# A change to a kernel

A Trainium2 kernel in raw Bass. Each change is traced through the code before it is run; then its result is given, and at the end why.

## The reference

~~~python
import numpy as np
import jax
import jax.numpy as jnp
def _softmax(x, axis=-1):
    return jax.nn.softmax(x, axis=axis)
def _gelu(x):
    return jax.nn.gelu(x, approximate=True)
def _silu(x):
    return jax.nn.silu(x)
def _sigmoid(x):
    return jax.nn.sigmoid(x)
def _layernorm(x, axis=-1, eps=1e-05):
    m = jnp.mean(x, axis=axis, keepdims=True)
    v = jnp.var(x, axis=axis, keepdims=True)
    return (x - m) / jnp.sqrt(v + eps)
def _scatter_add(tgt, idx, src, axis=0):
    return tgt.at[idx].add(src)
def _segment_sum(src, seg, n):
    return jax.ops.segment_sum(src, seg, n)
kernel_name = 'mk_adj_resnorm_d1_adj_r2_49085e'
def setup_inputs(seed: int=0):
    np.random.seed(seed)
    _w = jnp.asarray
    def _rec_inputs():
        import jax
        import jax.numpy as jnp
        _gk = jax.random.key(seed)
        x = -0.0006008 + 1.001 * jax.random.normal(jax.random.fold_in(_gk, 1), (8192, 128), jnp.float32)
        _a = jax.random.bernoulli(jax.random.fold_in(_gk, 2), 0.000976562, (8192, 8192))
        _a = jnp.logical_or(_a, jnp.eye(8192, dtype=bool))
        _af = _a.astype(jnp.float32)
        _af = _af * jax.random.uniform(jax.random.fold_in(_gk, 3), (8192, 8192), jnp.float32, 0.05, 1)
        adj = _af
        return (x, adj)
    x, adj = _rec_inputs()
    def _L0_gnn_setup():
        import jax, jax.numpy as jnp
        import numpy as np
        N = 5000
        F = 128
        key = jax.random.key(seed)
        k1, k2 = jax.random.split(key)
        x = jax.random.normal(k1, (N, F), dtype=jnp.float32)
        A = jax.random.uniform(k2, (N, N), dtype=jnp.float32)
        W = jnp.ones((F,), dtype=jnp.float32)
        return {'input': x, 'A': A, 'W': W}
    _L0_gnn_all = _L0_gnn_setup()
    _L0_gnn_in = {k: v for k, v in _L0_gnn_all.items() if k in ('W',)}
    del _L0_gnn_all
    return {'x': x, 'adj': adj, 'L0_gnn_W': _L0_gnn_in['W']}
def reference(x, adj, L0_gnn_W):
    import jax
    import jax.numpy as jnp
    def _L0_gnn_ref(input, A, W):
        import jax, jax.numpy as jnp
        import numpy as np
        N = 5000
        F = 128
        hidden = input * W
        return A @ hidden
    x = _layernorm(x + _L0_gnn_ref(x, adj, L0_gnn_W), axis=-1)
    return x
_drawn_inputs = setup_inputs
def setup_inputs(seed=0):
    import zlib
    import numpy as np
    out = dict(_drawn_inputs(seed))
    spreads = {'L0_gnn_W': (1.0, 0.2)}
    factors = {}
    for name, (base, spread) in spreads.items():
        noise = np.random.default_rng([zlib.crc32(name.encode()), seed]).standard_normal(out[name].shape)
        drawn = base * np.exp(spread * noise) if base else spread * noise
        out[name] = jnp.asarray(drawn.astype(out[name].dtype))
    for name, factor in factors.items():
        out[name] = (out[name] * factor).astype(out[name].dtype)
    return out
~~~

## The kernel

This version passes the check below.

~~~python
from contextlib import ExitStack
import concourse.bass as bass
from concourse import mybir
F32 = mybir.dt.float32
F32R = mybir.dt.float32r
ALU = mybir.AluOpType
ACT = mybir.ActivationFunctionType
P = 128
ROWS = 512
CHUNKS = 4
EPS = 1e-5
LINE = 2048
RAW = 6
HI = 3
LO = 3
XSEMS = 4
BANKS = 7
FIRST = 6
FINE = 4
HALVED = 8
APART = 10
WARM = 6
COPY_AFTER = 2
TURN_AFTER = 2
STATS_AFTER = 4
ROOT_AFTER = 6
NORM_AFTER = 7
STORE_AFTER = 16
def tile_at(t, tpg):
    if t < FIRST * tpg:
        return t % FIRST, t // FIRST
    return t // tpg, t % tpg
def resnorm_program(nc, x, head, adj, w, ident, out):
    _, NC, F = x.shape
    TILES = FINE + adj.shape[0]
    TPG = NC // CHUNKS
    GROUPS = TILES // TPG
    BLOCKS = ROWS // P
    assert F == P and GROUPS * ROWS == NC * P
    assert FINE <= min(FIRST, RAW) and FINE + HALVED == 2 * RAW and FIRST < BANKS
    def last_tile(g):
        return FIRST * (TPG - 1) + g if g < FIRST else (g + 1) * TPG - 1
    def epilogue_from(g):
        if g == 0:
            return last_tile(FIRST - 1)
        return max(last_tile(g), epilogue_from(g - 1) + APART)
    def epilogue_of(t, after):
        return [g for g in range(GROUPS - 1) if epilogue_from(g) + after == t]
    def pieces(t):
        n = CHUNKS if t < FINE else 2 if t < FINE + HALVED else 1
        return [slice(i * CHUNKS // n, (i + 1) * CHUNKS // n) for i in range(n)]
    def made(t, i=None):
        before = sum(len(pieces(u)) for u in range(min(t, FINE + HALVED))) + max(t - FINE - HALVED, 0)
        return before + (len(pieces(t)) if i is None else i + 1)
    with ExitStack() as ctx:
        def sb(name, shape, dt=F32, align=LINE):
            return ctx.enter_context(nc.sbuf_tensor(name, shape, dt, align_bytes=align))
        def sem(name):
            return ctx.enter_context(nc.semaphore(name))
        x_sb = sb("x_sb", [P, NC, F])
        x_hi = sb("x_hi", [P, NC, F], F32R)
        x_lo = sb("x_lo", [P, NC, F], F32R)
        raw = sb("raw", [P, RAW, CHUNKS, ROWS])
        a_hi = sb("a_hi", [P, HI, CHUNKS, ROWS], F32R)
        a_lo = sb("a_lo", [P, LO, CHUNKS, ROWS], F32R)
        yT = sb("yT", [P, ROWS])
        z = sb("z", [P, BLOCKS, F])
        o_sb = sb("o_sb", [P, BLOCKS, F])
        ident_sb = sb("ident_sb", [P, P])
        w_sb = sb("w_sb", [P, 1], align=32)
        stats = sb("stats", [P, BLOCKS, 6], align=32)
        mean = sb("mean", [P, BLOCKS], align=32)
        gap = sb("gap", [P, BLOCKS], align=32)
        within = sb("within", [P, BLOCKS], align=32)
        var = sb("var", [P, BLOCKS], align=32)
        root = sb("root", [P, BLOCKS], align=32)
        rstd0 = sb("rstd0", [P, BLOCKS], align=32)
        newton = sb("newton", [P, BLOCKS], align=32)
        rstd = sb("rstd", [P, BLOCKS], align=32)
        sums = ctx.enter_context(nc.psum_tensor("sums", [P, BANKS, ROWS], F32))
        turned = ctx.enter_context(nc.psum_tensor("turned", [P, BLOCKS, F], F32))
        consts_loaded = sem("consts_loaded")
        x_loaded = [sem(f"x_loaded{i}") for i in range(XSEMS)]
        first_loaded = [[sem(f"first_loaded{t}_{c}") for c in range(CHUNKS)] for t in range(FINE)]
        half_loaded = [[sem(f"half_loaded{s}_{h}") for h in range(2)] for s in range(RAW)]
        tile_loaded = [sem(f"tile_loaded{s}") for s in range(RAW)]
        first_x_loaded = sem("first_x_loaded")
        zeros_made = sem("zeros_made")
        x_hi_made = sem("x_hi_made")
        x_lo_made = sem("x_lo_made")
        hi_made = sem("hi_made")
        lo_made = sem("lo_made")
        tile_used = sem("tile_used")
        sums_copied = sem("sums_copied")
        sums_turned = sem("sums_turned")
        vec_step = sem("vec_step")
        var_made = sem("var_made")
        root_made = sem("root_made")
        rows_made = sem("rows_made")
        rows_stored = sem("rows_stored")
        CONSTS = 2 * 16
        STATS_STEPS = 1 + BLOCKS + 6
        VEC_STEPS = STATS_STEPS + 4
        def piece_landed(t, i):
            if t < FINE:
                return first_loaded[t][i], 16
            if t < FINE + HALVED:
                return half_loaded[t % RAW][i], 16 * (1 if t < FINE + RAW else 2)
            return tile_loaded[t % RAW], 16 * (t // RAW - 1)
        block = ctx.enter_context(nc.Block())
        @block.sync
        def _(sp):
            def load_x(k):
                if k >= XSEMS:
                    sp.wait_ge(x_hi_made, k - XSEMS + 2)
                cs = slice(k * CHUNKS + (1 if k == 0 else 0), (k + 1) * CHUNKS)
                sp.dma_start(x_sb[:, cs], x[:, cs]).then_inc(x_loaded[k % XSEMS], 16)
            def load(t):
                if t >= RAW:
                    sp.wait_ge(lo_made, made(t - RAW))
                for i, cs in enumerate(pieces(t)):
                    landed, _ = piece_landed(t, i)
                    if t >= FINE:
                        sp.dma_start(raw[:, t % RAW, cs], adj[t - FINE, :, cs]).then_inc(landed, 16)
                    elif (t, i) != (0, 0):
                        sp.dma_start(raw[:, t, i], head[t, i]).then_inc(landed, 16)
            def store(g, b0=0, b1=BLOCKS):
                sp.wait_ge(rows_made, g * BLOCKS + b1)
                sp.dma_start(out[g, :, b0:b1], o_sb[:, b0:b1]).then_inc(rows_stored, 16)
            sp.dma_start(x_sb[:, 0], x[:, 0]).then_inc(first_x_loaded, 16)
            for t in range(TILES):
                g, k = tile_at(t, TPG)
                if g == 0:
                    load_x(k)
                load(t)
                if t == 2 * FIRST:
                    sp.dma_start(w_sb[:, :], w).then_inc(consts_loaded, 16)
                    sp.dma_start(ident_sb[:, :], ident).then_inc(consts_loaded, 16)
                for done in epilogue_of(t, STORE_AFTER):
                    store(done)
            for done in range(GROUPS - 1):
                if epilogue_from(done) + STORE_AFTER >= TILES:
                    store(done)
            store(GROUPS - 1, 0, BLOCKS // 2)
            store(GROUPS - 1, BLOCKS // 2, BLOCKS)
            sp.wait_ge(rows_stored, 16 * (GROUPS + 1))
        @block.scalar
        def _(act):
            def split_x(k):
                cs = slice(k * CHUNKS + (1 if k == 0 else 0), (k + 1) * CHUNKS)
                act.wait_ge(x_loaded[k % XSEMS], 16 * (k // XSEMS + 1))
                act.activation(x_hi[:, cs], x_sb[:, cs], ACT.Copy).then_inc(x_hi_made, 1)
            def split_tile(t):
                if t >= HI:
                    act.wait_ge(tile_used, t - HI + 1)
                for i, cs in enumerate(pieces(t)):
                    landed, count = piece_landed(t, i)
                    act.wait_ge(landed, count)
                    act.activation(a_hi[:, t % HI, cs], raw[:, t % RAW, cs], ACT.Copy).then_inc(hi_made, 1)
                    if (t, i) == (0, 0):
                        split_x(0)
            def copy_sums(g):
                act.wait_ge(tile_used, last_tile(g) + 1)
                if g:
                    act.wait_ge(sums_turned, g)
                else:
                    act.wait_ge(consts_loaded, CONSTS)
                act.activation(yT[:, :], sums[:, g % BANKS], ACT.Copy, scale=w_sb[:, 0:1])\
                   .then_inc(sums_copied, 1)
            def take_root(g):
                act.wait_ge(var_made, g + 1)
                act.activation(root[:, :], var[:, :], ACT.Sqrt).then_inc(root_made, 1)
            act.dma_start(raw[:, 0, 0], head[0, 0]).then_inc(first_loaded[0][0], 16)
            act.activation(root[0:1, 0:1], nc.const_aps.tensor(1.0, (1, 1), F32), ACT.Sqrt)
            act.wait_ge(first_x_loaded, 16)
            act.activation(x_hi[:, 0], x_sb[:, 0], ACT.Copy).then_inc(x_hi_made, 1)
            for t in range(TILES):
                g, k = tile_at(t, TPG)
                if g == 0 and k > 0:
                    split_x(k)
                split_tile(t)
                for done in epilogue_of(t, COPY_AFTER):
                    copy_sums(done)
                for done in epilogue_of(t, ROOT_AFTER):
                    take_root(done)
            copy_sums(GROUPS - 1)
            take_root(GROUPS - 1)
        @block.gpsimd
        def _(pool):
            for k in range(TPG):
                cs = slice(k * CHUNKS, (k + 1) * CHUNKS)
                pool.wait_ge(x_hi_made, k + 2)
                if k == TPG - 1:
                    pool.wait_ge(tile_used, 1)
                pool.tensor_tensor(x_lo[:, cs], x_sb[:, cs], x_hi[:, cs].bitcast(F32),
                                   ALU.subtract).then_inc(x_lo_made, 1)
        @block.vector
        def _(vec):
            def split_tile(t):
                if t >= LO:
                    vec.wait_ge(tile_used, t - LO + 1)
                for i, cs in enumerate(pieces(t)):
                    vec.wait_ge(hi_made, made(t, i))
                    vec.tensor_tensor(a_lo[:, t % LO, cs], raw[:, t % RAW, cs],
                                      a_hi[:, t % HI, cs].bitcast(F32), ALU.subtract).then_inc(lo_made, 1)
            def residual(g):
                done = g * VEC_STEPS
                vec.wait_ge(sums_turned, g + 1)
                vec.tensor_tensor(z[:, :, :], turned[:, :, :], x_sb[:, g * BLOCKS:(g + 1) * BLOCKS],
                                  ALU.add).then_inc(vec_step, 1)
                vec.wait_ge(vec_step, done + 1)
                for b in range(BLOCKS // 2):
                    vec.bn_stats(stats[:, b], z[:, b]).then_inc(vec_step, 1)
            def variance(g):
                done = g * VEC_STEPS
                for b in range(BLOCKS // 2, BLOCKS):
                    vec.bn_stats(stats[:, b], z[:, b]).then_inc(vec_step, 1)
                vec.wait_ge(vec_step, done + (1 + BLOCKS))
                vec.tensor_tensor(mean[:, :], stats[:, :, 1], stats[:, :, 4], ALU.add).then_inc(vec_step, 1)
                vec.tensor_tensor(gap[:, :], stats[:, :, 1], stats[:, :, 4], ALU.subtract).then_inc(vec_step, 1)
                vec.tensor_tensor(within[:, :], stats[:, :, 2], stats[:, :, 5], ALU.add).then_inc(vec_step, 1)
                vec.wait_ge(vec_step, done + (4 + BLOCKS))
                vec.tensor_scalar(mean[:, :], mean[:, :], 0.5, None, ALU.mult).then_inc(vec_step, 1)
                vec.tensor_tensor(gap[:, :], gap[:, :], gap[:, :], ALU.mult).then_inc(vec_step, 1)
                vec.tensor_scalar(within[:, :], within[:, :], 1.0 / F, EPS, ALU.mult, ALU.add)\
                   .then_inc(vec_step, 1)
                vec.wait_ge(vec_step, done + (7 + BLOCKS))
                vec.scalar_tensor_tensor(out=var[:, :], in0=gap[:, :], scalar=0.25, in1=within[:, :],
                                         op0=ALU.mult, op1=ALU.add).then_inc(var_made, 1)
            def factor(g):
                done = g * VEC_STEPS + STATS_STEPS
                vec.wait_ge(root_made, g + 1)
                vec.reciprocal(rstd0[:, :], root[:, :]).then_inc(vec_step, 1)
                vec.wait_ge(vec_step, done + 1)
                vec.scalar_tensor_tensor(out=newton[:, :], in0=rstd0[:, :], scalar=-0.5, in1=rstd0[:, :],
                                         op0=ALU.mult, op1=ALU.mult).then_inc(vec_step, 1)
                vec.wait_ge(vec_step, done + 2)
                vec.tensor_tensor(newton[:, :], newton[:, :], var[:, :], ALU.mult).then_inc(vec_step, 1)
                vec.wait_ge(vec_step, done + 3)
                vec.scalar_tensor_tensor(out=rstd[:, :], in0=newton[:, :], scalar=1.5, in1=rstd0[:, :],
                                         op0=ALU.add, op1=ALU.mult).then_inc(vec_step, 1)
            def rows(g):
                vec.wait_ge(vec_step, (g + 1) * VEC_STEPS)
                if g:
                    vec.wait_ge(rows_stored, 16 * g)
                for b in range(BLOCKS):
                    vec.tensor_scalar(o_sb[:, b], z[:, b], mean[:, b:b + 1], rstd[:, b:b + 1],
                                      ALU.subtract, ALU.mult).then_inc(rows_made, 1)
            vec.memset(x_lo[:, NC - CHUNKS:].bitcast(F32), 0.0).then_inc(zeros_made, 1)
            for t in range(TILES):
                split_tile(t)
                for done in epilogue_of(t, STATS_AFTER):
                    residual(done)
                for done in epilogue_of(t, STATS_AFTER + 1):
                    variance(done)
                for done in epilogue_of(t, NORM_AFTER):
                    factor(done)
                for done in epilogue_of(t, NORM_AFTER + 1):
                    rows(done)
            residual(GROUPS - 1)
            variance(GROUPS - 1)
            factor(GROUPS - 1)
            rows(GROUPS - 1)
        @block.tensor
        def _(pe):
            def products(t):
                g, k = tile_at(t, TPG)
                bank = g % BANKS
                if g == 0 and k > 0:
                    pe.wait_ge(x_hi_made, k + 2)
                if k == 0 and g >= BANKS:
                    pe.wait_ge(sums_copied, g - BANKS + 1)
                def high(chunks):
                    for c in range(chunks.start, chunks.stop):
                        pe.matmul(sums[:, bank], x_hi[:, k * CHUNKS + c], a_hi[:, t % HI, c],
                                  start=(k == 0 and c == 0), stop=False)
                def low(chunks):
                    for c in range(chunks.start, chunks.stop):
                        mm = pe.matmul(sums[:, bank], x_hi[:, k * CHUNKS + c], a_lo[:, t % LO, c],
                                       start=False, stop=(k == TPG - 1 and c == CHUNKS - 1))
                    return mm
                def rest_of_x():
                    if g == 0:
                        pe.wait_ge(x_lo_made, k + 1)
                    for c in range(CHUNKS):
                        mm = pe.matmul(sums[:, bank], x_lo[:, k * CHUNKS + c], a_hi[:, t % HI, c],
                                       start=False, stop=False)
                    return mm
                if t < FINE:
                    for i, cs in enumerate(pieces(t)):
                        if t == 0 and i < 2:
                            pe.wait_ge(x_hi_made, i + 1)
                        pe.wait_ge(hi_made, made(t, i))
                        high(cs)
                        pe.wait_ge(lo_made, made(t, i))
                        low(cs)
                    mm = rest_of_x()
                else:
                    for i, cs in enumerate(pieces(t)):
                        pe.wait_ge(hi_made, made(t, i))
                        high(cs)
                    rest_of_x()
                    for i, cs in enumerate(pieces(t)):
                        pe.wait_ge(lo_made, made(t, i))
                        mm = low(cs)
                mm.then_inc(tile_used, 1)
            def turn(g):
                pe.wait_ge(sums_copied, g + 1)
                if g == 0:
                    pe.wait_ge(consts_loaded, CONSTS)
                else:
                    pe.wait_ge(vec_step, (g - 1) * VEC_STEPS + 1)
                for b in range(BLOCKS):
                    mm = pe.transpose(turned[:, b], yT[:, b * P:(b + 1) * P], ident_sb[:, :])
                mm.then_inc(sums_turned, 1)
            pe.wait_ge(zeros_made, 1)
            for _ in range(WARM):
                pe.matmul(sums[:, BANKS - 1], x_lo[:, NC - 1], x_lo[:, NC - CHUNKS:], start=True, stop=True)
            for t in range(TILES):
                products(t)
                for done in epilogue_of(t, TURN_AFTER):
                    turn(done)
            turn(GROUPS - 1)
def kernel(x, adj, L0_gnn_W):
    import numpy as np
    import concourse.bacc as bacc
    from concourse.bass_utils import run_bass_kernel_spmd
    n, f = x.shape
    groups, chunks = n // ROWS, n // P
    tiles = chunks // CHUNKS
    adj_t = np.asarray(adj).reshape(groups, ROWS, tiles, CHUNKS, P).transpose(0, 2, 4, 3, 1)
    order = [tile_at(t, tiles) for t in range(groups * tiles)]
    arrays = {
        "x_l": np.ascontiguousarray(np.asarray(x).reshape(chunks, P, f).transpose(1, 0, 2)),
        "head_l": np.stack([adj_t[g, k].transpose(1, 0, 2) for g, k in order[:FINE]]),
        "adj_l": np.stack([adj_t[g, k] for g, k in order[FINE:]]),
        "w_l": np.asarray(L0_gnn_W).reshape(f, 1),
        "ident_l": np.eye(P, dtype=np.float32),
    }
    nc = bacc.Bacc("TRN2", target_bir_lowering=False, num_devices=1)
    aps = [nc.dram_tensor(name, a.shape, F32, kind="ExternalInput").ap() for name, a in arrays.items()]
    out = nc.dram_tensor("out_l", [groups, P, ROWS // P, f], F32, kind="ExternalOutput").ap()
    resnorm_program(nc, *aps, out)
    r = run_bass_kernel_spmd(nc, [arrays], core_ids=[0])
    return r.results[0]["out_l"].transpose(0, 2, 1, 3).reshape(n, f)
~~~

## The check

Each version is built for the chip and then run in the instruction-level simulator with its race detector on. The run must end, and the outputs must be finite and agree with the reference within bounds. A version can fail by a data race, a semaphore race, a deadlock, NaN or inf, wrong values, a read of memory that it has not written, or a refusal by the build. The simulator fills memory that was never written with NaN and refuses most reads of bytes that still belong to an earlier tile.

## Change 1, to the kernel above

~~~diff
--- before.py
+++ after.py
@@ -13,29 +13,38 @@
 RAW = 6
 HI = 3
 LO = 3
-XSEMS = 4
+XRING = 4
+RESID = 2
+ZRING = 2
+SQUARE = 32
 BANKS = 7
 FIRST = 6
 FINE = 4
 HALVED = 8
 APART = 10
 WARM = 6
-COPY_AFTER = 2
-TURN_AFTER = 2
-STATS_AFTER = 4
-ROOT_AFTER = 6
-NORM_AFTER = 7
-STORE_AFTER = 16
+TURN_AFTER = 3
+SUM_AFTER = 4
+SPLIT_SUM_AFTER = 5
+MEAN_AFTER = 8
+SQUARE_AFTER = 10
+SQUARES_SUM_AFTER = 11
+SPLIT_SQUARES_AFTER = 12
+VAR_AFTER = 15
+ROOT_AFTER = 16
+FACTOR_AFTER = 17
+STORE_AFTER = 19
 def tile_at(t, tpg):
     if t < FIRST * tpg:
         return t % FIRST, t // FIRST
     return t // tpg, t % tpg
-def resnorm_program(nc, x, head, adj, w, ident, out):
+def resnorm_program(nc, x, xT, head, adj, w, ident, quarter, out):
     _, NC, F = x.shape
     TILES = FINE + adj.shape[0]
     TPG = NC // CHUNKS
     GROUPS = TILES // TPG
     BLOCKS = ROWS // P
+    STRIPS = ROWS // SQUARE
     assert F == P and GROUPS * ROWS == NC * P
     assert FINE <= min(FIRST, RAW) and FINE + HALVED == 2 * RAW and FIRST < BANKS
     def last_tile(g):
@@ -57,17 +66,35 @@
             return ctx.enter_context(nc.sbuf_tensor(name, shape, dt, align_bytes=align))
         def sem(name):
             return ctx.enter_context(nc.semaphore(name))
-        x_sb = sb("x_sb", [P, NC, F])
+        x_sb = sb("x_sb", [P, XRING, CHUNKS, F])
         x_hi = sb("x_hi", [P, NC, F], F32R)
         x_lo = sb("x_lo", [P, NC, F], F32R)
         raw = sb("raw", [P, RAW, CHUNKS, ROWS])
         a_hi = sb("a_hi", [P, HI, CHUNKS, ROWS], F32R)
         a_lo = sb("a_lo", [P, LO, CHUNKS, ROWS], F32R)
+        x_res = sb("x_res", [P, RESID, ROWS])
+        zT = sb("zT", [P, ROWS])
+        zs = sb("zs", [P, ZRING, STRIPS, SQUARE])
+        squares = sb("squares", [P, STRIPS, SQUARE])
+        rows = sb("rows", [P, STRIPS, SQUARE])
         yT = sb("yT", [P, ROWS])
         z = sb("z", [P, BLOCKS, F])
         o_sb = sb("o_sb", [P, BLOCKS, F])
+        quarter_sb = sb("quarter_sb", [P, P])
+        quarter_r = sb("quarter_r", [P, P], F32R)
         ident_sb = sb("ident_sb", [P, P])
         w_sb = sb("w_sb", [P, 1], align=32)
+        eps = sb("eps", [P, 1], align=32)
+        sum_z = sb("sum_z", [P, STRIPS], align=64)
+        sum_parts = sb("sum_parts", [P, 2, STRIPS], F32R, align=128)
+        mean_z = sb("mean_z", [P, STRIPS], align=64)
+        sum_sq = sb("sum_sq", [P, STRIPS], align=64)
+        sq_parts = sb("sq_parts", [P, 2, STRIPS], F32R, align=128)
+        var_z = sb("var_z", [P, STRIPS], align=64)
+        root_z = sb("root_z", [P, STRIPS], align=64)
+        rstd0_z = sb("rstd0_z", [P, STRIPS], align=64)
+        newton_z = sb("newton_z", [P, STRIPS], align=64)
+        rstd_z = sb("rstd_z", [P, STRIPS], align=64)
         stats = sb("stats", [P, BLOCKS, 6], align=32)
         mean = sb("mean", [P, BLOCKS], align=32)
         gap = sb("gap", [P, BLOCKS], align=32)
@@ -80,7 +107,10 @@
         sums = ctx.enter_context(nc.psum_tensor("sums", [P, BANKS, ROWS], F32))
         turned = ctx.enter_context(nc.psum_tensor("turned", [P, BLOCKS, F], F32))
         consts_loaded = sem("consts_loaded")
-        x_loaded = [sem(f"x_loaded{i}") for i in range(XSEMS)]
+        quarter_made = sem("quarter_made")
+        eps_made = sem("eps_made")
+        x_loaded = [sem(f"x_loaded{i}") for i in range(XRING)]
+        res_loaded = [sem(f"res_loaded{i}") for i in range(RESID)]
         first_loaded = [[sem(f"first_loaded{t}_{c}") for c in range(CHUNKS)] for t in range(FINE)]
         half_loaded = [[sem(f"half_loaded{s}_{h}") for h in range(2)] for s in range(RAW)]
         tile_loaded = [sem(f"tile_loaded{s}") for s in range(RAW)]
@@ -91,6 +121,23 @@
         hi_made = sem("hi_made")
         lo_made = sem("lo_made")
         tile_used = sem("tile_used")
+        zT_made = sem("zT_made")
+        z_turned = sem("z_turned")
+        sum_made = sem("sum_made")
+        sum_hi_made = sem("sum_hi_made")
+        sum_lo_made = sem("sum_lo_made")
+        sums_spread = sem("sums_spread")
+        mean_made = sem("mean_made")
+        z_centred = sem("z_centred")
+        squared = sem("squared")
+        sum_sq_made = sem("sum_sq_made")
+        sq_hi_made = sem("sq_hi_made")
+        sq_lo_made = sem("sq_lo_made")
+        squares_spread = sem("squares_spread")
+        var_z_made = sem("var_z_made")
+        root_z_made = sem("root_z_made")
+        rstd_step = sem("rstd_step")
+        strips_made = sem("strips_made")
         sums_copied = sem("sums_copied")
         sums_turned = sem("sums_turned")
         vec_step = sem("vec_step")
@@ -98,7 +145,7 @@
         root_made = sem("root_made")
         rows_made = sem("rows_made")
         rows_stored = sem("rows_stored")
-        CONSTS = 2 * 16
+        CONSTS = 3 * 16
         STATS_STEPS = 1 + BLOCKS + 6
         VEC_STEPS = STATS_STEPS + 4
         def piece_landed(t, i):
@@ -111,10 +158,11 @@
         @block.sync
         def _(sp):
             def load_x(k):
-                if k >= XSEMS:
-                    sp.wait_ge(x_hi_made, k - XSEMS + 2)
-                cs = slice(k * CHUNKS + (1 if k == 0 else 0), (k + 1) * CHUNKS)
-                sp.dma_start(x_sb[:, cs], x[:, cs]).then_inc(x_loaded[k % XSEMS], 16)
+                if k >= XRING:
+                    sp.wait_ge(x_lo_made, k - XRING + 1)
+                c0 = 1 if k == 0 else 0
+                sp.dma_start(x_sb[:, k % XRING, c0:], x[:, k * CHUNKS + c0:(k + 1) * CHUNKS])\
+                  .then_inc(x_loaded[k % XRING], 16)
             def load(t):
                 if t >= RAW:
                     sp.wait_ge(lo_made, made(t - RAW))
@@ -124,10 +172,17 @@
                         sp.dma_start(raw[:, t % RAW, cs], adj[t - FINE, :, cs]).then_inc(landed, 16)
                     elif (t, i) != (0, 0):
                         sp.dma_start(raw[:, t, i], head[t, i]).then_inc(landed, 16)
-            def store(g, b0=0, b1=BLOCKS):
-                sp.wait_ge(rows_made, g * BLOCKS + b1)
-                sp.dma_start(out[g, :, b0:b1], o_sb[:, b0:b1]).then_inc(rows_stored, 16)
-            sp.dma_start(x_sb[:, 0], x[:, 0]).then_inc(first_x_loaded, 16)
+            def load_residual(g):
+                if g >= RESID:
+                    sp.wait_ge(zT_made, g - RESID + 1)
+                sp.dma_start(x_res[:, g % RESID], xT[g]).then_inc(res_loaded[g % RESID], 16)
+            def store(g):
+                sp.wait_ge(strips_made, g + 1)
+                sp.dma_start(out[g], rows[:, :, :]).then_inc(rows_stored, 16)
+            def store_last(b0, b1):
+                sp.wait_ge(rows_made, b1)
+                sp.dma_start(out[GROUPS - 1, :, b0 * F:b1 * F], o_sb[:, b0:b1]).then_inc(rows_stored, 16)
+            sp.dma_start(x_sb[:, 0, 0], x[:, 0]).then_inc(first_x_loaded, 16)
             for t in range(TILES):
                 g, k = tile_at(t, TPG)
                 if g == 0:
@@ -136,20 +191,24 @@
                 if t == 2 * FIRST:
                     sp.dma_start(w_sb[:, :], w).then_inc(consts_loaded, 16)
                     sp.dma_start(ident_sb[:, :], ident).then_inc(consts_loaded, 16)
+                    sp.dma_start(quarter_sb[:, :], quarter).then_inc(consts_loaded, 16)
+                for soon in epilogue_of(t, 0):
+                    load_residual(soon)
                 for done in epilogue_of(t, STORE_AFTER):
                     store(done)
             for done in range(GROUPS - 1):
                 if epilogue_from(done) + STORE_AFTER >= TILES:
                     store(done)
-            store(GROUPS - 1, 0, BLOCKS // 2)
-            store(GROUPS - 1, BLOCKS // 2, BLOCKS)
+            store_last(0, BLOCKS // 2)
+            store_last(BLOCKS // 2, BLOCKS)
             sp.wait_ge(rows_stored, 16 * (GROUPS + 1))
         @block.scalar
         def _(act):
             def split_x(k):
-                cs = slice(k * CHUNKS + (1 if k == 0 else 0), (k + 1) * CHUNKS)
-                act.wait_ge(x_loaded[k % XSEMS], 16 * (k // XSEMS + 1))
-                act.activation(x_hi[:, cs], x_sb[:, cs], ACT.Copy).then_inc(x_hi_made, 1)
+                c0 = 1 if k == 0 else 0
+                act.wait_ge(x_loaded[k % XRING], 16 * (k // XRING + 1))
+                act.activation(x_hi[:, k * CHUNKS + c0:(k + 1) * CHUNKS], x_sb[:, k % XRING, c0:], ACT.Copy)\
+                   .then_inc(x_hi_made, 1)
             def split_tile(t):
                 if t >= HI:
                     act.wait_ge(tile_used, t - HI + 1)
@@ -159,41 +218,85 @@
                     act.activation(a_hi[:, t % HI, cs], raw[:, t % RAW, cs], ACT.Copy).then_inc(hi_made, 1)
                     if (t, i) == (0, 0):
                         split_x(0)
-            def copy_sums(g):
-                act.wait_ge(tile_used, last_tile(g) + 1)
-                if g:
-                    act.wait_ge(sums_turned, g)
-                else:
-                    act.wait_ge(consts_loaded, CONSTS)
-                act.activation(yT[:, :], sums[:, g % BANKS], ACT.Copy, scale=w_sb[:, 0:1])\
+            def make_quarter():
+                act.wait_ge(consts_loaded, CONSTS)
+                act.activation(quarter_r[:, :], quarter_sb[:, :], ACT.Copy).then_inc(quarter_made, 1)
+            def high_of_sums(g):
+                act.wait_ge(sum_made, g + 1)
+                if g:
+                    act.wait_ge(sums_spread, g)
+                act.activation(sum_parts[:, 0], sum_z[:, :], ACT.Copy).then_inc(sum_hi_made, 1)
+            def square(g):
+                act.wait_ge(z_centred, g + 1)
+                if g:
+                    act.wait_ge(sum_sq_made, g)
+                act.activation(squares[:, :, :], zs[:, g % ZRING], ACT.Square).then_inc(squared, 1)
+            def high_of_squares(g):
+                act.wait_ge(sum_sq_made, g + 1)
+                if g:
+                    act.wait_ge(squares_spread, g)
+                act.activation(sq_parts[:, 0], sum_sq[:, :], ACT.Copy).then_inc(sq_hi_made, 1)
+            def take_root(g):
+                act.wait_ge(var_z_made, g + 1)
+                if g:
+                    act.wait_ge(rstd_step, 4 * g)
+                act.activation(root_z[:, :], var_z[:, :], ACT.Sqrt).then_inc(root_z_made, 1)
+            def copy_last_sums():
+                act.wait_ge(tile_used, TILES)
+                act.activation(yT[:, :], sums[:, (GROUPS - 1) % BANKS], ACT.Copy, scale=w_sb[:, 0:1])\
                    .then_inc(sums_copied, 1)
-            def take_root(g):
-                act.wait_ge(var_made, g + 1)
+            def take_last_root():
+                act.wait_ge(var_made, 1)
                 act.activation(root[:, :], var[:, :], ACT.Sqrt).then_inc(root_made, 1)
             act.dma_start(raw[:, 0, 0], head[0, 0]).then_inc(first_loaded[0][0], 16)
             act.activation(root[0:1, 0:1], nc.const_aps.tensor(1.0, (1, 1), F32), ACT.Sqrt)
             act.wait_ge(first_x_loaded, 16)
-            act.activation(x_hi[:, 0], x_sb[:, 0], ACT.Copy).then_inc(x_hi_made, 1)
+            act.activation(x_hi[:, 0], x_sb[:, 0, 0], ACT.Copy).then_inc(x_hi_made, 1)
             for t in range(TILES):
                 g, k = tile_at(t, TPG)
                 if g == 0 and k > 0:
                     split_x(k)
                 split_tile(t)
-                for done in epilogue_of(t, COPY_AFTER):
-                    copy_sums(done)
+                if t == 4 * FIRST:
+                    make_quarter()
+                for done in epilogue_of(t, SPLIT_SUM_AFTER):
+                    high_of_sums(done)
+                for done in epilogue_of(t, SQUARE_AFTER):
+                    square(done)
+                for done in epilogue_of(t, SPLIT_SQUARES_AFTER):
+                    high_of_squares(done)
                 for done in epilogue_of(t, ROOT_AFTER):
                     take_root(done)
-            copy_sums(GROUPS - 1)
-            take_root(GROUPS - 1)
+            copy_last_sums()
+            take_last_root()
         @block.gpsimd
         def _(pool):
-            for k in range(TPG):
+            def low_of_x(k):
                 cs = slice(k * CHUNKS, (k + 1) * CHUNKS)
                 pool.wait_ge(x_hi_made, k + 2)
                 if k == TPG - 1:
                     pool.wait_ge(tile_used, 1)
-                pool.tensor_tensor(x_lo[:, cs], x_sb[:, cs], x_hi[:, cs].bitcast(F32),
+                pool.tensor_tensor(x_lo[:, cs], x_sb[:, k % XRING], x_hi[:, cs].bitcast(F32),
                                    ALU.subtract).then_inc(x_lo_made, 1)
+            def centre(g):
+                pool.wait_ge(mean_made, g + 1)
+                pool.tensor_tensor(zs[:, g % ZRING], zs[:, g % ZRING],
+                                   mean_z[:, :].unsqueeze(2).to_broadcast([P, STRIPS, SQUARE]),
+                                   ALU.subtract).then_inc(z_centred, 1)
+            def scale(g):
+                pool.wait_ge(rstd_step, 4 * (g + 1))
+                if g:
+                    pool.wait_ge(rows_stored, 16 * g)
+                pool.tensor_tensor(rows[:, :, :], zs[:, g % ZRING],
+                                   rstd_z[:, :].unsqueeze(2).to_broadcast([P, STRIPS, SQUARE]),
+                                   ALU.mult).then_inc(strips_made, 1)
+            for k in range(TPG):
+                low_of_x(k)
+            for t in range(TILES + FACTOR_AFTER):
+                for done in epilogue_of(t, MEAN_AFTER):
+                    centre(done)
+                for done in epilogue_of(t, FACTOR_AFTER):
+                    scale(done)
         @block.vector
         def _(vec):
             def split_tile(t):
@@ -203,64 +306,110 @@
                     vec.wait_ge(hi_made, made(t, i))
                     vec.tensor_tensor(a_lo[:, t % LO, cs], raw[:, t % RAW, cs],
                                       a_hi[:, t % HI, cs].bitcast(F32), ALU.subtract).then_inc(lo_made, 1)
-            def residual(g):
-                done = g * VEC_STEPS
-                vec.wait_ge(sums_turned, g + 1)
-                vec.tensor_tensor(z[:, :, :], turned[:, :, :], x_sb[:, g * BLOCKS:(g + 1) * BLOCKS],
+            def turn(g):
+                vec.wait_ge(tile_used, last_tile(g) + 1)
+                vec.wait_ge(res_loaded[g % RESID], 16 * (g // RESID + 1))
+                if g == 0:
+                    vec.wait_ge(consts_loaded, CONSTS)
+                vec.scalar_tensor_tensor(out=zT[:, :], in0=sums[:, g % BANKS], scalar=w_sb[:, 0:1],
+                                         in1=x_res[:, g % RESID], op0=ALU.mult, op1=ALU.add)\
+                   .then_inc(zT_made, 1)
+                vec.wait_ge(zT_made, g + 1)
+                if g >= ZRING:
+                    vec.wait_ge(strips_made, g - ZRING + 1)
+                vec.transpose(zs[:, g % ZRING].rearrange("p a b -> p (a b)"), zT[:, :]).then_inc(z_turned, 1)
+            def sum_up(g):
+                vec.wait_ge(z_turned, g + 1)
+                vec.reduce_sum(sum_z[:, :], zs[:, g % ZRING], axis=mybir.AxisListType.X).then_inc(sum_made, 1)
+            def low_of_sums(g):
+                vec.wait_ge(sum_hi_made, g + 1)
+                vec.tensor_tensor(sum_parts[:, 1], sum_z[:, :], sum_parts[:, 0].bitcast(F32), ALU.subtract)\
+                   .then_inc(sum_lo_made, 1)
+            def mean_of(g):
+                vec.wait_ge(sums_spread, g + 1)
+                vec.tensor_tensor(mean_z[:, :], turned[:, 0, 0:STRIPS], turned[:, 0, STRIPS:2 * STRIPS], ALU.add)\
+                   .then_inc(mean_made, 1)
+            def sum_squares(g):
+                vec.wait_ge(squared, g + 1)
+                vec.reduce_sum(sum_sq[:, :], squares[:, :, :], axis=mybir.AxisListType.X)\
+                   .then_inc(sum_sq_made, 1)
+            def low_of_squares(g):
+                vec.wait_ge(sq_hi_made, g + 1)
+                vec.tensor_tensor(sq_parts[:, 1], sum_sq[:, :], sq_parts[:, 0].bitcast(F32), ALU.subtract)\
+                   .then_inc(sq_lo_made, 1)
+            def variance(g):
+                vec.wait_ge(squares_spread, g + 1)
+                vec.scalar_tensor_tensor(out=var_z[:, :], in0=turned[:, 0, 2 * STRIPS:3 * STRIPS], scalar=eps[:, 0:1],
+                                         in1=turned[:, 0, 3 * STRIPS:4 * STRIPS], op0=ALU.add, op1=ALU.add).then_inc(var_z_made, 1)
+            def factor(g):
+                vec.wait_ge(root_z_made, g + 1)
+                vec.reciprocal(rstd0_z[:, :], root_z[:, :]).then_inc(rstd_step, 1)
+                vec.wait_ge(rstd_step, 4 * g + 1)
+                vec.scalar_tensor_tensor(out=newton_z[:, :], in0=rstd0_z[:, :], scalar=-0.5, in1=rstd0_z[:, :],
+                                         op0=ALU.mult, op1=ALU.mult).then_inc(rstd_step, 1)
+                vec.wait_ge(rstd_step, 4 * g + 2)
+                vec.tensor_tensor(newton_z[:, :], newton_z[:, :], var_z[:, :], ALU.mult).then_inc(rstd_step, 1)
+                vec.wait_ge(rstd_step, 4 * g + 3)
+                if g:
+                    vec.wait_ge(strips_made, g)
+                vec.scalar_tensor_tensor(out=rstd_z[:, :], in0=newton_z[:, :], scalar=1.5, in1=rstd0_z[:, :],
+                                         op0=ALU.add, op1=ALU.mult).then_inc(rstd_step, 1)
+            def last_rows():
+                vec.wait_ge(sums_turned, 1)
+                vec.tensor_tensor(z[:, :, :], turned[:, :, :], x_sb[:, (TPG - 1) % XRING],
                                   ALU.add).then_inc(vec_step, 1)
-                vec.wait_ge(vec_step, done + 1)
-                for b in range(BLOCKS // 2):
+                vec.wait_ge(vec_step, 1)
+                for b in range(BLOCKS):
                     vec.bn_stats(stats[:, b], z[:, b]).then_inc(vec_step, 1)
-            def variance(g):
-                done = g * VEC_STEPS
-                for b in range(BLOCKS // 2, BLOCKS):
-                    vec.bn_stats(stats[:, b], z[:, b]).then_inc(vec_step, 1)
-                vec.wait_ge(vec_step, done + (1 + BLOCKS))
+                vec.wait_ge(vec_step, 1 + BLOCKS)
                 vec.tensor_tensor(mean[:, :], stats[:, :, 1], stats[:, :, 4], ALU.add).then_inc(vec_step, 1)
                 vec.tensor_tensor(gap[:, :], stats[:, :, 1], stats[:, :, 4], ALU.subtract).then_inc(vec_step, 1)
                 vec.tensor_tensor(within[:, :], stats[:, :, 2], stats[:, :, 5], ALU.add).then_inc(vec_step, 1)
-                vec.wait_ge(vec_step, done + (4 + BLOCKS))
+                vec.wait_ge(vec_step, 4 + BLOCKS)
                 vec.tensor_scalar(mean[:, :], mean[:, :], 0.5, None, ALU.mult).then_inc(vec_step, 1)
                 vec.tensor_tensor(gap[:, :], gap[:, :], gap[:, :], ALU.mult).then_inc(vec_step, 1)
                 vec.tensor_scalar(within[:, :], within[:, :], 1.0 / F, EPS, ALU.mult, ALU.add)\
                    .then_inc(vec_step, 1)
-                vec.wait_ge(vec_step, done + (7 + BLOCKS))
+                vec.wait_ge(vec_step, 7 + BLOCKS)
                 vec.scalar_tensor_tensor(out=var[:, :], in0=gap[:, :], scalar=0.25, in1=within[:, :],
                                          op0=ALU.mult, op1=ALU.add).then_inc(var_made, 1)
-            def factor(g):
-                done = g * VEC_STEPS + STATS_STEPS
-                vec.wait_ge(root_made, g + 1)
+                vec.wait_ge(root_made, 1)
                 vec.reciprocal(rstd0[:, :], root[:, :]).then_inc(vec_step, 1)
-                vec.wait_ge(vec_step, done + 1)
+                vec.wait_ge(vec_step, STATS_STEPS + 1)
                 vec.scalar_tensor_tensor(out=newton[:, :], in0=rstd0[:, :], scalar=-0.5, in1=rstd0[:, :],
                                          op0=ALU.mult, op1=ALU.mult).then_inc(vec_step, 1)
-                vec.wait_ge(vec_step, done + 2)
+                vec.wait_ge(vec_step, STATS_STEPS + 2)
                 vec.tensor_tensor(newton[:, :], newton[:, :], var[:, :], ALU.mult).then_inc(vec_step, 1)
-                vec.wait_ge(vec_step, done + 3)
+                vec.wait_ge(vec_step, STATS_STEPS + 3)
                 vec.scalar_tensor_tensor(out=rstd[:, :], in0=newton[:, :], scalar=1.5, in1=rstd0[:, :],
                                          op0=ALU.add, op1=ALU.mult).then_inc(vec_step, 1)
-            def rows(g):
-                vec.wait_ge(vec_step, (g + 1) * VEC_STEPS)
-                if g:
-                    vec.wait_ge(rows_stored, 16 * g)
+                vec.wait_ge(vec_step, VEC_STEPS)
                 for b in range(BLOCKS):
                     vec.tensor_scalar(o_sb[:, b], z[:, b], mean[:, b:b + 1], rstd[:, b:b + 1],
                                       ALU.subtract, ALU.mult).then_inc(rows_made, 1)
+            vec.memset(eps[:, :], EPS).then_inc(eps_made, 1)
+            vec.wait_ge(eps_made, 1)
             vec.memset(x_lo[:, NC - CHUNKS:].bitcast(F32), 0.0).then_inc(zeros_made, 1)
-            for t in range(TILES):
-                split_tile(t)
-                for done in epilogue_of(t, STATS_AFTER):
-                    residual(done)
-                for done in epilogue_of(t, STATS_AFTER + 1):
+            for t in range(TILES + FACTOR_AFTER):
+                if t < TILES:
+                    split_tile(t)
+                for done in epilogue_of(t, TURN_AFTER):
+                    turn(done)
+                for done in epilogue_of(t, SUM_AFTER):
+                    sum_up(done)
+                for done in epilogue_of(t, SPLIT_SUM_AFTER):
+                    low_of_sums(done)
+                for done in epilogue_of(t, MEAN_AFTER):
+                    mean_of(done)
+                for done in epilogue_of(t, SQUARES_SUM_AFTER):
+                    sum_squares(done)
+                for done in epilogue_of(t, SPLIT_SQUARES_AFTER):
+                    low_of_squares(done)
+                for done in epilogue_of(t, VAR_AFTER):
                     variance(done)
-                for done in epilogue_of(t, NORM_AFTER):
+                for done in epilogue_of(t, FACTOR_AFTER):
                     factor(done)
-                for done in epilogue_of(t, NORM_AFTER + 1):
-                    rows(done)
-            residual(GROUPS - 1)
-            variance(GROUPS - 1)
-            factor(GROUPS - 1)
-            rows(GROUPS - 1)
+            last_rows()
         @block.tensor
         def _(pe):
             def products(t):
@@ -269,7 +418,7 @@
                 if g == 0 and k > 0:
                     pe.wait_ge(x_hi_made, k + 2)
                 if k == 0 and g >= BANKS:
-                    pe.wait_ge(sums_copied, g - BANKS + 1)
+                    pe.wait_ge(zT_made, g - BANKS + 1)
                 def high(chunks):
                     for c in range(chunks.start, chunks.stop):
                         pe.matmul(sums[:, bank], x_hi[:, k * CHUNKS + c], a_hi[:, t % HI, c],
@@ -304,12 +453,26 @@
                         pe.wait_ge(lo_made, made(t, i))
                         mm = low(cs)
                 mm.then_inc(tile_used, 1)
-            def turn(g):
-                pe.wait_ge(sums_copied, g + 1)
+            def spread_sums(g):
                 if g == 0:
-                    pe.wait_ge(consts_loaded, CONSTS)
-                else:
-                    pe.wait_ge(vec_step, (g - 1) * VEC_STEPS + 1)
+                    pe.wait_ge(quarter_made, 1)
+                pe.wait_ge(sum_hi_made, g + 1)
+                pe.wait_ge(sum_lo_made, g + 1)
+                if g:
+                    pe.wait_ge(mean_made, g)
+                pe.matmul(turned[:, 0, 0:2 * STRIPS], quarter_r[:, :], sum_parts[:, :, :], start=True, stop=True)\
+                  .then_inc(sums_spread, 1)
+            def spread_squares(g):
+                pe.wait_ge(sq_hi_made, g + 1)
+                pe.wait_ge(sq_lo_made, g + 1)
+                if g:
+                    pe.wait_ge(var_z_made, g)
+                pe.matmul(turned[:, 0, 2 * STRIPS:4 * STRIPS], quarter_r[:, :], sq_parts[:, :, :], start=True, stop=True)\
+                  .then_inc(squares_spread, 1)
+            def turn_last():
+                pe.wait_ge(sums_copied, 1)
+                pe.wait_ge(consts_loaded, CONSTS)
+                pe.wait_ge(var_z_made, GROUPS - 1)
                 for b in range(BLOCKS):
                     mm = pe.transpose(turned[:, b], yT[:, b * P:(b + 1) * P], ident_sb[:, :])
                 mm.then_inc(sums_turned, 1)
@@ -318,9 +481,11 @@
                 pe.matmul(sums[:, BANKS - 1], x_lo[:, NC - 1], x_lo[:, NC - CHUNKS:], start=True, stop=True)
             for t in range(TILES):
                 products(t)
-                for done in epilogue_of(t, TURN_AFTER):
-                    turn(done)
-            turn(GROUPS - 1)
+                for done in epilogue_of(t, SPLIT_SUM_AFTER):
+                    spread_sums(done)
+                for done in epilogue_of(t, SPLIT_SQUARES_AFTER):
+                    spread_squares(done)
+            turn_last()
 def kernel(x, adj, L0_gnn_W):
     import numpy as np
     import concourse.bacc as bacc
@@ -332,14 +497,19 @@
     order = [tile_at(t, tiles) for t in range(groups * tiles)]
     arrays = {
         "x_l": np.ascontiguousarray(np.asarray(x).reshape(chunks, P, f).transpose(1, 0, 2)),
+        "xT_l": np.ascontiguousarray(np.asarray(x).reshape(groups, ROWS, f)[:-1].transpose(0, 2, 1)),
         "head_l": np.stack([adj_t[g, k].transpose(1, 0, 2) for g, k in order[:FINE]]),
         "adj_l": np.stack([adj_t[g, k] for g, k in order[FINE:]]),
         "w_l": np.asarray(L0_gnn_W).reshape(f, 1),
         "ident_l": np.eye(P, dtype=np.float32),
+        "quarter_l": np.tile(np.eye(SQUARE, dtype=np.float32) / f, (P // SQUARE, P // SQUARE)),
     }
     nc = bacc.Bacc("TRN2", target_bir_lowering=False, num_devices=1)
     aps = [nc.dram_tensor(name, a.shape, F32, kind="ExternalInput").ap() for name, a in arrays.items()]
-    out = nc.dram_tensor("out_l", [groups, P, ROWS // P, f], F32, kind="ExternalOutput").ap()
+    out = nc.dram_tensor("out_l", [groups, P, ROWS], F32, kind="ExternalOutput").ap()
     resnorm_program(nc, *aps, out)
     r = run_bass_kernel_spmd(nc, [arrays], core_ids=[0])
-    return r.results[0]["out_l"].transpose(0, 2, 1, 3).reshape(n, f)
+    out_l = r.results[0]["out_l"]
+    strips = out_l[:-1].reshape(groups - 1, f // SQUARE, SQUARE, ROWS // SQUARE, SQUARE)
+    last = out_l[-1].reshape(P, ROWS // P, f).transpose(1, 0, 2).reshape(ROWS, f)
+    return np.concatenate([strips.transpose(0, 3, 2, 1, 4).reshape(n - ROWS, f), last])
~~~

### Trace

1. The diff, hunk by hunk.
- Constants: `XRING = 4`, `RESID = 2`, `ZRING = 2`, `SQUARE = 32`, and new `*_AFTER` offsets.
- SBUF: `x_sb` becomes a ring of 4 tiles. `x_res`, `zT`, `zs`, `squares`, `rows`, the quarter matrices and the `*_z` statistics are new. PSUM keeps `sums` (7 banks) and `turned` (1 bank).
- Semaphores: one per new stage; `CONSTS` becomes 48.
- sync: ring reuse waits on `x_lo_made`; `load_residual`, `store` and `store_last` are new or changed.
- scalar: `make_quarter`, `high_of_sums`, `square`, `high_of_squares`, `take_root`.
- gpsimd: `centre` and `scale`.
- vector: `turn` through `factor`, then `last_rows`.
- tensor: `spread_sums` and `spread_squares` write `turned[:, 0, 0:32]` and `turned[:, 0, 32:64]`; then `turn_last`.
- Host: `xT_l`, `quarter_l`, and a new output layout.

2. Numbers. NC=64, TPG=16, GROUPS=16, TILES=256, STRIPS=16. `last_tile(g)` is 90+g below 6, then 16g+15. `epilogue_from` gives 95, 105, 115, ..., 225 for g=0..13, and 239 for g=14.

3. Space. `x_sb` falls from 32768 to 8192 bytes per partition. `x_res` 4096, `zT` 2048, `zs` 4096, `squares` 2048, `rows` 2048 and two 2048-aligned quarter matrices come to less than the 24576 saved. Space closes.

4. `x_sb` ring. `load_x(4)` waits `x_lo_made >= 1`. The pool's subtraction for k=0 waited `x_hi_made >= 2`, so both readers of slot 0 are done. `load_x(15)` fills slot 3 and nothing overwrites it. `last_rows` reads `(TPG - 1) % XRING` = 3, which holds chunks 60..63, the rows of group 15. Closed.

5. Do the loop bounds drop a stage? For g=14: variance at 254, `take_root` at 255 (ACT's last trip), factor at 256. Vector and pool run to 272. Store offset 258 is caught by the loop after the tiles. PE splits come at 244 and 251. Nothing is dropped.

6. Bank reuse in `sums`. g=7 starts at t=112 and waits `zT_made >= 1`, made by `turn(0)` at t=98. g=15 starts at 240 and waits for 9, made at 178. `turn` waits `tile_used >= last_tile(g) + 1`, so its read follows the last matmul. Closed.

7. Layout. `zT` has features on partitions. The 32×32 block transpose puts feature block a, node i of strip s at partition 32a+i, column 32s+j. `quarter_l` adds the four partitions equal modulo 32 and divides by 128, which gives the mean for every partition. The host's `transpose(0, 3, 2, 1, 4)` yields (group, strip, node, block, feature). Correct.

8. WAR and RAW among the SBUF statistics.
- `zT` is overwritten after `sum_up` waited `z_turned`. The `zs` slot waits `strips_made >= g - 1`.
- `sum_z` is rewritten after vector waited `sum_hi_made`. `sum_parts[:, 1]` is rewritten after `mean_of` waited `sums_spread`; half 0 waits `sums_spread` on ACT.
- `mean_z` is rewritten at e+18, after `sum_squares(g)` waited `squared`, which followed `z_centred`.
- `rstd_z` waits `strips_made >= g`; `rows` waits `rows_stored >= 16*g`. `eps` is followed by `wait_ge(eps_made, 1)`.
- All closed by those lines. Final `rows_stored`: 15 + 2 stores = 17, equal to GROUPS + 1.

9. Deadlock? Sync at t=e+19 issues `load(t)` before `store(g)`, which needs `factor(g)` after tile e+17, already loaded. Scalar waits at e+16 for variance at e+15. `load_residual(g)` at e waits for an earlier `turn(g-2)`. Pool does `scale(g)` at e+17, then `centre(g+1)` at e+18, the order in which vector produces their inputs. No cycle.

10. Operands. `centre` and `scale` on gpsimd touch SBUF only. `turn` reads one PSUM tensor and one SBUF tensor. However, `mean_of` reads `turned[:, 0, 0:STRIPS]` and `turned[:, 0, STRIPS:2 * STRIPS]`, both from PSUM, and `variance` does the same with columns 32:48 and 48:64. The Trainium skill, "PSUM — Partial Sum Buffer", says a Vector instruction may take one tensor input from PSUM; a second reads as zeros on the chip, with no error. On the chip the low halves would be lost, a small error because they hold only the rounding remainders. Whether the builder refuses this or the simulator models it is not stated. The operand rule is broken; its visible effect is open.

11. The `turned` bank. Writers: `spread_sums(g)` at e+5 and `spread_squares(g)` at e+12. Readers: `mean_of(g)` at e+8 and `variance(g)` at e+15. Next group's e is e+10, so `spread_sums(g+1)` sits at e+15. Are it and `variance(g)` ordered? Take g=0: t=110.
- Vector at 110: `split_tile(110)`, `low_of_sums(1)` (increments `sum_lo_made` to 2), then `variance(0)`, which waits `squares_spread >= 1`, met at tile 107.
- PE at 110: `products(110)`, then waits `sum_hi_made >= 2`, `sum_lo_made >= 2` and `mean_made >= 1`. All are increments made before `variance(0)` in vector order.
- PE names `var_z_made` only in `spread_squares` and `turn_last`. `spread_squares(1)` at 117 comes too late. `hi_made(110)` and `lo_made(110)` also precede `variance(0)`.
So a PE write to columns 0:32 and a Vector read of columns 32:64, same bank and all quadrants, have no ordering edge. The columns are disjoint, but the same skill page places the collision at bank × quadrant, and says disjoint columns still collide.

12. Other pairs in that bank. `spread_squares(g)` follows `mean_of(g)` through `mean_made`, `z_centred`, `squared` and the squares split. `mean_of(g+1)` waits `sums_spread`, issued after `spread_squares(g)` on PE, and matmuls complete in order. `turn_last` waits `var_z_made >= 15`. These are ordered. Only the pair of step 11 is open, for g=0..12; g=13 gives variance at 240 and the next spread at 244. That last pair is ordered, since PE passes `lo_made` for tile 244.

13. Does time hide it? After its last low piece PE still has four low matmuls before the spread, while vector has two tiny instructions. An actual overlap is unlikely, but only pace separates them. A detector that goes by ordering edges and banks would report it; one that goes by bytes or by simulated time could stay silent.

14. `start=True` of one spread clears bits for the other's columns, but each is a single-matmul group, so no sum is lost.

15. Weighing. The missing edge between `variance(g)` and `spread_sums(g+1)` on the bank of `turned` is present in the order graph on every schedule. The two-PSUM-input operands are a second fault, which would come first only if the build refuses them. The forecast is a data race by PSUM bank conflict, first at tile 110, with a build refusal or a quiet pass as alternatives.

Verdict before the run: it fails with a data race (chance of passing: 27 in 100).

### Result

The version was refused by the build.

~~~text
AssertionError: tensor_tensor: in0 and in1 cannot both be in PSUM; an instruction reads at most one non-scalar input from PSUM (copy one to SBUF first)
  line 510, in kernel: resnorm_program(nc, *aps, out)
  line 300, in resnorm_program: @block.vector
  line 403, in _: mean_of(done)
  line 330, in mean_of: vec.tensor_tensor(mean_z[:, :], turned[:, 0, 0:STRIPS], turned[:, 0, STRIPS:2 * STRIPS], ALU.add)\
~~~

## Trying a fix

Step 10 found it: `mean_of`, line 330, gives `tensor_tensor` two `turned` inputs, and `variance` repeats the slip. Accumulating the high and low products in PSUM leaves each reader one input. The patch also adds step 11's missing edge, `var_z_made` before `spread_sums`.

~~~diff
--- before.py
+++ after.py
@@ -328,5 +328,5 @@
             def mean_of(g):
                 vec.wait_ge(sums_spread, g + 1)
-                vec.tensor_tensor(mean_z[:, :], turned[:, 0, 0:STRIPS], turned[:, 0, STRIPS:2 * STRIPS], ALU.add)\
+                vec.tensor_copy(mean_z[:, :], turned[:, 0, 0:STRIPS])\
                    .then_inc(mean_made, 1)
             def sum_squares(g):
@@ -340,6 +340,6 @@
             def variance(g):
                 vec.wait_ge(squares_spread, g + 1)
-                vec.scalar_tensor_tensor(out=var_z[:, :], in0=turned[:, 0, 2 * STRIPS:3 * STRIPS], scalar=eps[:, 0:1],
-                                         in1=turned[:, 0, 3 * STRIPS:4 * STRIPS], op0=ALU.add, op1=ALU.add).then_inc(var_z_made, 1)
+                vec.tensor_scalar(var_z[:, :], turned[:, 0, 2 * STRIPS:3 * STRIPS], eps[:, 0:1], None, ALU.add)\
+                   .then_inc(var_z_made, 1)
             def factor(g):
                 vec.wait_ge(root_z_made, g + 1)
@@ -461,5 +461,7 @@
                 if g:
                     pe.wait_ge(mean_made, g)
-                pe.matmul(turned[:, 0, 0:2 * STRIPS], quarter_r[:, :], sum_parts[:, :, :], start=True, stop=True)\
+                    pe.wait_ge(var_z_made, g)
+                pe.matmul(turned[:, 0, 0:STRIPS], quarter_r[:, :], sum_parts[:, 0], start=True, stop=False)
+                pe.matmul(turned[:, 0, 0:STRIPS], quarter_r[:, :], sum_parts[:, 1], start=False, stop=True)\
                   .then_inc(sums_spread, 1)
             def spread_squares(g):
@@ -468,5 +470,6 @@
                 if g:
                     pe.wait_ge(var_z_made, g)
-                pe.matmul(turned[:, 0, 2 * STRIPS:4 * STRIPS], quarter_r[:, :], sq_parts[:, :, :], start=True, stop=True)\
+                pe.matmul(turned[:, 0, 2 * STRIPS:3 * STRIPS], quarter_r[:, :], sq_parts[:, 0], start=True, stop=False)
+                pe.matmul(turned[:, 0, 2 * STRIPS:3 * STRIPS], quarter_r[:, :], sq_parts[:, 1], start=False, stop=True)\
                   .then_inc(squares_spread, 1)
             def turn_last():
~~~

Each Vector instruction now reads one PSUM tensor. The two matmuls of a pair are adjacent on PE, so no other `start=True` falls between them, and only the second increments. The new wait at tile e+15 needs `variance` of the previous group, whose squares were spread at e+12, so no cycle forms. Space is unchanged. The main risk is a refusal of the Vector transpose or the broadcast operands, which the first refusal may have hidden. Chance of passing: 77 in 100.

The patched version passed the check.

The run confirms that the patched version builds and passes; it was not run on a chip. The patch cures the operand fault: PE sums each pair of halves in PSUM. The wait on `var_z_made` closes step 11's pair, but no run tested it alone. The `mean_made` wait in `spread_sums` is redundant. "Each Vector instruction now reads one PSUM tensor" should say at most one.

## Why change 1 failed

The rule that decides the case is the builder's: an instruction takes at most one non-scalar input from PSUM. The Trainium skill, "PSUM — Partial Sum Buffer", gives the same limit for VectorE. In the first passing kernel `residual` read `turned` together with `x_sb`, an SBUF operand, and so kept to it.

The build refuses this version, so no program exists and nothing reaches a chip.

The trace in hindsight. Step 10 found the exact operands and said "The operand rule is broken; its visible effect is open". Step 15 then ranked the race first, saying the operands come first "only if the build refuses them". The error is in that ranking: the check lists a refusal by the build as a failure, and a refusal precedes every simulated access. A plain static breach of an operand rule, visible in one line, deserved first place over a race needing a run.

The second hazard, in steps 11 to 13, recounts correctly: for g = 0..12, `variance(g)` and `spread_sums(g+1)` fall at the same t with no edge between them. Whether the race detector would report it was not run, because the patched version already carries the missing edge.

To carry over. When a change adds Vector instructions that read PSUM, count the non-scalar PSUM inputs of each one before tracing any ordering. Rank two such inputs in one instruction as a build refusal, ahead of any race.
